# A change to a kernel

A Trainium2 kernel in Tile. Each change is traced through the code before it is run; then its result is given, and at the end why.

## The inputs

From the reference program:

~~~python
kernel_name = 'mk_conv_seq_d2_conv_nchw256_82dc86'
~~~

The reference program's inputs, by name, type and shape:

~~~text
x: float32 [2, 256, 64, 64]
L0_conv_conv_w: float32 [64, 256, 3, 3]
L0_conv_conv_b: float32 [64]
L0_conv_bn_gamma: float32 [64]
L0_conv_bn_beta: float32 [64]
L0_conv_bn_mean: float32 [64]
L0_conv_bn_var: float32 [64]
L0_conv_prelu_w: float32 [1]
L1_conv_g_w: float32 [128, 256]
L1_conv_g_b: float32 [128]
L1_conv_theta_w: float32 [128, 256]
L1_conv_theta_b: float32 [128]
L1_conv_phi_w: float32 [128, 256]
L1_conv_phi_b: float32 [128]
L1_conv_wf_w: float32 [1, 256]
L1_conv_wf_b: float32 [1]
L1_conv_wz_w: float32 [256, 128]
L1_conv_wz_b: float32 [256]
L1_conv_bn_gamma: float32 [256]
L1_conv_bn_beta: float32 [256]
L1_conv_bn_mean: float32 [256]
L1_conv_bn_var: float32 [256]
~~~

## The kernel

This version passes the check below. Parts that the changes do not touch are left out, as marked.

~~~python
from contextlib import ExitStack
import concourse.bass as bass
from concourse import mybir
from concourse.bass import ds, ts
from concourse.masks import make_identity
from concourse._compat import with_exitstack
F32 = mybir.dt.float32
BF16 = mybir.dt.bfloat16
I32 = mybir.dt.int32
U32 = mybir.dt.uint32
I16 = mybir.dt.int16
AF = mybir.ActivationFunctionType
ALU = mybir.AluOpType
AX = mybir.AxisListType
PSUM = bass.MemoryType.PSUM
DRAM = bass.MemoryType.DRAM
P = 128
HW = 64
N = HW * HW
CB = 512
NCB = N // CB
NT = N // P
CT = 2
CR = 64
CI = 128
G = 2
EPS = 1e-5
HALVINGS = 26
# ... lines 29 to 40 stand in the diff
    nc = tc.nc
    with ExitStack() as keep:
        flag = keep.enter_context(tc.tile_pool(name="flag", bufs=1))
        rows_i = flag.tile([1, 1], I32, name="rows_i")
        sparse_path(tc, a, out, rows_i)
        n = nc.values_load(
            rows_i[0:1, 0:1],
            min_val=0,
            max_val=1 << 16,
# ... lines 50 to 56 left out
class Beside:
    def __init__(self):
        self.pieces, self.now = [], 0.0
    def add(self, at, piece):
        self.pieces.append((at + self.now, piece))
        self.pieces.sort(key=lambda p: p[0])
    def step(self, dt):
        self.now += dt
        while self.pieces and self.pieces[0][0] <= self.now:
            self.pieces.pop(0)[1]()
    def rest(self):
        while self.pieces:
            self.pieces.pop(0)[1]()
@with_exitstack
def sparse_path(ctx: ExitStack, tc, a, out, rows_i):
    nc = tc.nc
    x = a["x"]
    B = x.shape[0]
    const = ctx.enter_context(tc.tile_pool(name="const", bufs=1))
    xpool = ctx.enter_context(tc.tile_pool(name="xpool", bufs=1))
    one = ctx.enter_context(tc.tile_pool(name="one", bufs=1))
    room = ctx.enter_context(tc.tile_pool(name="room", bufs=1))
    work = ctx.enter_context(tc.tile_pool(name="work", bufs=2))
    small = ctx.enter_context(tc.tile_pool(name="small", bufs=1))
    dram = ctx.enter_context(tc.tile_pool(name="dram", bufs=1, space=DRAM))
# ... lines 82 to 92 stand in the diff
        xv = x[b].rearrange("(k p) n -> p k n", p=P)
        for r0, r1 in PARTS:
            for kc in range(CT):
                cols = ds(r0 * HW, (r1 - r0) * HW)
                nc.sync.dma_start(out=x_sb[:, kc, cols], in_=xv[:, kc, cols])
        xs.append(x_sb)
    v1 = const.tile([P, 5, CT], F32, name="v1")
    nc.sync.dma_start(out=v1, in_=a["vec1"])
    vci = const.tile([P, 5], F32, name="vci")
    nc.sync.dma_start(out=vci, in_=a["vec_ci"])
    gw_sb = const.tile([P, CT, CG], F32, name="gw_sb")
    nc.sync.dma_start(out=gw_sb[:, :, 0:CI], in_=a["g_wt"].rearrange("(k p) o -> p k o", p=P))
    gb_sb = const.tile([P, CG], F32, name="gb_sb")
    nc.sync.dma_start(out=gb_sb[:, 0:CI], in_=a["g_b"].to_broadcast((P, CI)))
    wz_sb = const.tile([P, CT * P], F32, name="wz_sb")
    nc.sync.dma_start(out=wz_sb, in_=a["wz_wt"])
    tp = room.tile([P, 3, CT * P], F32, name="tp", tag="S6")
# ... lines 110 to 112 left out
    s1 = const.tile([P, CT], F32, name="s1")
    b1 = const.tile([P, CT], F32, name="b1")
    wb = tp[:, 2].rearrange("p (d o) -> p d o", d=2)
    wc = small.tile([P, CT, CI], F32, name="wc", tag="wc")
    def weights():
        nc.vector.tensor_scalar_add(s1, v1[:, 4, :], EPS)
        nc.scalar.activation(s1, s1, AF.Sqrt)
        nc.vector.reciprocal(s1, s1)
        nc.vector.tensor_mul(s1, s1, v1[:, 1, :])
        nc.vector.tensor_sub(b1, v1[:, 0, :], v1[:, 3, :])
        nc.vector.tensor_mul(b1, b1, s1)
        nc.vector.tensor_add(b1, b1, v1[:, 2, :])
        for d in range(2):
            nc.vector.tensor_copy(wb[:, d], vci[:, 2 + d : 3 + d].to_broadcast([P, CI]))
        for kc in range(CT):
            nc.vector.tensor_copy(wc[:, kc], b1[:, kc : kc + 1].to_broadcast([P, CI]))
    def weight_products():
        pw = ps_av.tile([P, 2, CT + 1], F32, name="pw", tag="av")
        for kc in range(CT):
            nc.tensor.matmul(pw[:, 0, kc : kc + 1], lhsT=ph_sb[:, ts(kc, P)], rhs=vci[:, 3:4], start=True, stop=True)
# ... lines 133 to 139 stand in the diff
        pc = ps_av.tile([P, CG], F32, name="pc", tag="av")
        for kc in range(CT):
            nc.tensor.matmul(pc, lhsT=wc[:, kc], rhs=gw_sb[:, kc], start=(kc == 0), stop=(kc == CT - 1))
# ... lines 143 to 149 stand in the diff
            u, v = us[:, 0, kc], us[:, 1, kc]
            nc.vector.tensor_add(v, w5[:, kc, :, 0], w5[:, kc, :, 2])
            nc.vector.tensor_add(u, v, w5[:, kc, :, 1])
            nc.vector.tensor_sub(v, v, w5[:, kc, :, 1])
        nc.vector.tensor_scalar_mul(us, us, 0.5)
    def taps(j, kc, dy):
        return us[:, j - 1, kc, dy] if j in (1, 2) else w5[:, kc, dy, j - j // 2]
    def combine(b, vs, part, engine, edge, between=lambda: None):
        r0, r1 = PARTS[part]
        xe = xs[b].rearrange("p k (h w d) -> p k h w d", w=HH, d=2)[:, :, r0:r1]
        x0, x1 = xe[:, :, :, :, 0], xe[:, :, :, :, 1]
        v = [t[:, :, r0:r1] for t in vs]
# ... lines 162 to 176 left out
    def pairs(b):
        return [room.tile([P, CT, HW, HH], F32, name=f"v{j}_{b}", tag=f"S{j}") for j in range(4)]
    def conv(b, vs, beside, ahead):
        e = room.tile([P, NCB, CB], F32, name=f"e_{b}", tag=f"S{4 + b}")
        R = CB // HW
        for jp in range(NCB // 2):
            ahead(jp)
            ps = ps_sim.tile([P, 4, R * HH], F32, name=f"cv_{b}_{jp}", tag="sim")
            for j in (0, 3, 1, 2):
                for i, (dy, kc) in enumerate((dy, kc) for dy in (1, 0, 2) for kc in range(CT)):
                    for h in range(2):
                        r = R * (2 * jp + h)
                        r0, r1 = max(r, 1 - dy), min(r + R, HW + 1 - dy)
                        nc.tensor.matmul(
                            ps[ts(h, CR), j, (r0 - r) * HH : (r1 - r) * HH],
                            lhsT=taps(j, kc, dy),
                            rhs=vs[j][:, kc, r0 + dy - 1 : r1 + dy - 1],
# ... lines 194 to 196 left out
                    beside.step(0.44)
            c = work.tile([P, 2, R * HH], F32, name=f"c_{b}_{jp}", tag="wa")
            nc.scalar.activation(c[:, 0], ps[:, 1], AF.Identity, bias=b0, scale=s0)
            nc.scalar.activation(c[:, 1], ps[:, 2], AF.Identity, scale=s0)
            y = work.tile([P, R * HH, 2], F32, name=f"y_{b}_{jp}", tag="wb")
# ... lines 202 to 206 left out
            t = work.tile([P, CB], F32, name=f"t_{b}_{jp}", tag="wa")
# ... lines 208 to 212 left out
    def thresholds(b, e, beside):
# ... lines 214 to 217 left out
            ps = ps_sim.tile([P, 2, 4, P], F32, name=f"tr_{b}_{jp}", tag="sim")
# ... lines 219 to 223 left out
            es = work.tile([P, 2, 4, CR], F32, name=f"es_{b}_{jp}", tag="wa")
# ... lines 225 to 227 left out
            sq = work.tile([P, 2, 4, CR], F32, name=f"sq_{b}_{jp}", tag="wb")
# ... lines 229 to 235 left out
        lim = small.tile([P, NT], F32, name=f"lim_{b}", tag="lim", bufs=2)
# ... lines 237 to 239 left out
        ps = ps_sim.tile([P, UN], F32, name=f"{name}_{b}_{q}", tag="sim")
# ... lines 241 to 263 left out
        nc.vector.tensor_tensor(tot, tot, lim.rearrange(two, d=2)[:, :, 0], ALU.is_le)
# ... lines 265 to 272 left out
    def listed(b, et, flag, got, beside, where):
        d = {}
        def counts():
            pp = ps_av.tile([P, 3, P], F32, name=f"pp_{b}", tag="av")
            nc.tensor.matmul(pp[:, 0, 0:NT], lhsT=tri, rhs=flag, start=True, stop=True)
            nc.tensor.matmul(pp[:, 1, 0:NT], lhsT=onesq, rhs=flag, start=True, stop=True)
            nc.tensor.transpose(pp[0:NT, 2], flag, ident)
            run = small.tile([P, NT], F32, name=f"run_{b}", tag="run")
            nc.vector.tensor_tensor_scan(run, onesq[:, 0:NT], pp[:, 1, 0:NT], 0.0, ALU.mult, ALU.add)
            nc.vector.tensor_scalar(left[:, b, 0:1], run[:, NT - 1 : NT], float(KB * P), None, ALU.is_gt)
            pos = small.tile([P, NT], F32, name=f"pos_{b}", tag="pos")
            nc.vector.tensor_sub(pos, run, pp[:, 1, 0:NT])
            nc.vector.tensor_add(pos, pos, pp[:, 0, 0:NT])
            keep = small.tile([NT, P], BF16, name=f"keep_{b}", tag="keep")
            nc.vector.tensor_scalar(keep, pp[0:NT, 2], -1.0, 2.0, ALU.mult, ALU.add)
            hi = small.tile([P, NT], F32, name=f"hi_{b}", tag="hi")
            nc.vector.tensor_scalar(hi, pos, float(P), None, ALU.is_ge)
            for k in range(2, KB):
                nc.vector.scalar_tensor_tensor(hi, pos, float(k * P), hi, ALU.is_ge, ALU.add)
            lo = small.tile([P, NT], F32, name=f"lo_{b}", tag="lo")
            nc.vector.scalar_tensor_tensor(lo, hi, -float(P), pos, ALU.mult, ALU.add)
            off = small.tile([P, NT], F32, name=f"off_{b}", tag="off")
            nc.vector.tensor_scalar(off, flag, -float(2 * N), float(2 * N), ALU.mult, ALU.add)
            nc.vector.tensor_add(lo, lo, off)
            om = room.tile([P, 2, N], BF16, name=f"om_{b}", tag="S6")
            ohl = om[:, 0].rearrange("p (t q) -> p t q", q=P)
            nc.vector.tensor_tensor(
                ohl,
                iota[:, None, :].to_broadcast([P, NT, P]),
                lo[:, :, None].to_broadcast([P, NT, P]),
                ALU.is_equal,
            )
            ohh = small.tile([P, NT, KB], F32, name=f"ohh_{b}", tag="ohh")
            nc.vector.tensor_tensor(
                ohh,
                iota[:, None, 0:KB].to_broadcast([P, NT, KB]),
                hi[:, :, None].to_broadcast([P, NT, KB]),
                ALU.is_equal,
            )
            val = small.tile([P, NT, 3, KB], BF16, name=f"val_{b}", tag="val")
            nc.vector.tensor_mul(val[:, :, 0], ohh, iota[:, 0:NT, None].to_broadcast([P, NT, KB]))
            nc.vector.tensor_scalar(val[:, :, 1], ohh, lane, None, ALU.mult)
            nc.vector.tensor_copy(val[:, :, 2], ohh)
            d.update(ohl=ohl, val=val, keep=keep, mask=om[:, 1])
        def keeping():
            kd = dram.tile([1, N], BF16, name=f"kd_{b}")
            nc.sync.dma_start(out=kd.rearrange("o (t p) -> (o t) p", p=P), in_=d["keep"])
            mask = d["mask"]
            nc.sync.dma_start(out=mask, in_=kd.to_broadcast((P, N)))
            got["mask"] = mask
        def numbers():
            ohl, val = d["ohl"], d["val"]
            pj = ps_av.tile([P, 3, KB], F32, name=f"pj_{b}", tag="av")
            for t in range(NT):
                nc.tensor.matmul(pj, lhsT=ohl[:, t], rhs=val[:, t], start=(t == 0), stop=(t == NT - 1))
            lst = small.tile([P, 3, KB], F32, name=f"lst_{b}", tag="lst")
            nc.vector.tensor_copy(lst, pj)
            row = small.tile([P, KB], F32, name=f"row_{b}", tag="row")
# ... lines 331 to 337 stand in the diff
                nc.gpsimd.indirect_dma_start(out=eb[:, k, 0], out_offset=None, in_=et, in_offset=at)
            for k in range(KB):
                at = bass.IndirectOffsetOnAxis(ap=idx[:, k : k + 1], axis=0)
                nc.gpsimd.indirect_dma_start(
                    out=xb[:, k],
                    out_offset=None,
                    in_=a["xt"].rearrange("b n c -> (b n) c"),
                    in_offset=at,
                    element_offset=b * N * CT * P,
                )
            d.update(lst=lst, xb=xb, eb=eb)
            keeping()
        def columns():
            xb, eb = d["xb"], d["eb"]
            nc.scalar.copy(eb[:, :, 1], eb[:, :, 0])
            pe = ps_av.tile([P, KB, P], F32, name=f"pe_{b}", tag="av")
            for k in range(KB):
                nc.tensor.transpose(pe[:, k], eb[:, k].rearrange("p d c -> p (d c)"), ident)
            ec = one.tile([P, KB, P], F32, name=f"ec_{b}", tag="ec")
            nc.scalar.copy(ec, pe)
            for k in range(KB):
                nc.scalar.mul(xb[:, k], xb[:, k], d["lst"][:, 2, k : k + 1])
            got.update(xb=xb, ec=ec)
        beside.add(where, counts)
        beside.add(where + 11.0, numbers)
        beside.add(where + 28.0, columns)
    def doubled(b, got, beside, at, gap):
        def part(ct, q):
            held = small.tile([P, 1], F32, name=f"held_{b}_{ct}_{q}", tag="held")
            nc.gpsimd.tensor_copy(held, beside.mark)
            xq = xs[b][:, ct, ts(q, UN)]
            nc.gpsimd.tensor_tensor(out=xq, in0=xq, in1=got["mask"][:, ts(q, UN)], op=ALU.mult)
        for q in range(NU):
            for ct in range(CT):
                beside.add(at + (CT * q + ct) * gap, lambda ct=ct, q=q: part(ct, q))
    def rows(b, e, got, beside, pace):
        mq = one.tile([P, KB, NU * 8], F32, name=f"mq_{b}", tag="mq")
        m8 = small.tile([P, KB, 8], F32, name=f"m8_{b}", tag="m8")
        zs = [room.tile([P, N], F32, name=f"z_{b}_{k}", tag=f"S{k}") for k in range(KB)]
        got.update(zs=zs)
        nbs = {}
        def one_unit(k, q):
            ps = unit(b, e, f"rw{k}", lambda h: got["ec"][ts(h, CR), k], q)
            nc.scalar.copy(zs[k][:, ts(q, UN)], ps)
            nc.vector.max(mq[:, k, ts(q, 8)], zs[k][:, ts(q, UN)])
        def threshold(k):
            nc.vector.max(m8[:, k], mq[:, k])
            z8 = small.tile([P, 8], F32, name=f"z8_{b}_{k}", tag="z8", bufs=2)
# ... lines 386 to 389 left out
            tau = small.tile([P, 1], F32, name=f"tau_{b}_{k}", tag="tau", bufs=2)
            nc.vector.tensor_reduce(tau, cs, AX.X, ALU.max)
            nc.vector.tensor_tensor(left[:, b, 1 + k : 2 + k], z8[:, 7:8], tau, ALU.is_gt)
            nb = small.tile([P, 1], F32, name=f"nb_{b}_{k}", tag="nb", bufs=4)
            nc.vector.scalar_tensor_tensor(nb, tau, -1.0, m8[:, k, 0:1], ALU.mult, ALU.subtract)
            nbs[k] = nb
        def relu(k, q):
            z = zs[k][:, ts(q, UN)]
            if q % 2 == 0:
                nc.scalar.activation(z, z, AF.Relu, bias=nbs[k])
            else:
                nc.vector.tensor_scalar(z, z, nbs[k], 0.0, ALU.add, ALU.max)
        for k in range(KB):
            for q in range(NU):
                beside.add((k * NU + q) * pace, lambda k=k, q=q: one_unit(k, q))
            beside.add((k + 1) * NU * pace, lambda k=k: threshold(k))
            for q in range(NU):
                beside.add(((k + 1) * NU + q) * pace + 0.3, lambda k=k, q=q: relu(k, q))
    def attend(b, got, beside):
        xb, zs = got["xb"], got["zs"]
        for j in range(NCB):
            ps = ps_sim.tile([P, CT, CB], F32, name=f"av_{b}_{j}", tag="sim")
            for ct in range(CT):
                for k in range(KB):
                    nc.tensor.matmul(
                        ps[:, ct],
                        lhsT=xb[:, k, ts(ct, P)],
                        rhs=zs[k][:, ts(j, CB)],
                        start=(k == 0),
                        stop=(k == KB - 1),
                    )
                beside.step(3.6)
            for ct in range(CT):
                dst = xs[b][:, ct, ts(j, CB)]
                nc.vector.scalar_tensor_tensor(dst, ps[:, ct], b1[:, ct : ct + 1], dst, ALU.add, ALU.add)
            beside.mark = dst[:, 0:1]
    def project(b, ga, m0, m1):
        ps = ps_av.tile([P, 3, CG], F32, name=f"g_{b}_{m0}", tag="av")
        for m in range(m0, m1):
            for kc in range(CT):
                nc.tensor.matmul(
                    ps[:, m - m0],
                    lhsT=xs[b][:, kc, ts(m, P)],
                    rhs=gw_sb[:, kc, :],
                    start=(kc == 0),
                    stop=(kc == CT - 1),
                )
# ... lines 437 to 456 stand in the diff
                nc.tensor.matmul(d[ct], lhsT=wz_sb[:, ts(ct, P)], rhs=d["yT"], start=True, stop=True)
        def summed():
            for ct in range(CT):
# ... lines 460 to 628 stand in the diff
                for h in range(2):
                    nc.tensor.matmul(
# ... lines 631 to 646 stand in the diff
        nc.gpsimd.tensor_scalar_mul(out, x, f)
    got = [{}, {}]
    beside = Beside()
    v = pairs(0)
    combine(0, v, 0, nc.vector, on_dve, tap_sums)
    s0 = const.tile([P, 1], F32, name="s0")
    b0 = const.tile([P, 1], F32, name="b0")
    nc.vector.tensor_scalar_add(s0, v0[:, 4:5], EPS)
    nc.scalar.activation(s0, s0, AF.Sqrt)
# ... lines 656 to 664 left out
    ident = const.tile([P, P], F32, name="ident")
    make_identity(nc, ident)
    onesq = const.tile([P, P], F32, name="onesq")
    nc.vector.memset(onesq, 1.0)
    tri = const.tile([P, P], F32, name="tri")
    nc.gpsimd.affine_select(
        out=tri, in_=onesq, pattern=[[1, P]], compare_op=ALU.is_gt, fill=0.0, base=0, channel_multiplier=-1
    )
    def counted(name, n, by_partition):
        t = const.tile([P, n], I32, name=f"{name}_i")
# ... lines 675 to 682 left out
    lane = as_f32("lane", counted("lane", 1, True), 1)
    low = const.tile([P, P], F32, name="low")
    nc.gpsimd.affine_select(
        out=low, in_=onesq, pattern=[[-1, P]], compare_op=ALU.is_gt, fill=0.0, base=0, channel_multiplier=1
# ... lines 687 to 690 left out
    left = const.tile([P, B, 1 + KB], F32, name="left")
    last = len(PARTS) - 1
    e0 = conv(0, v, beside, lambda jp: combine(0, v, jp + 1, nc.vector, on_dve) if 0 < jp < last else None)
    beside.rest()
    v = pairs(1)
    t0 = thresholds(0, e0, beside)
    nc.gpsimd.tensor_copy(small.tile([P, 1], F32, name="held", tag="held"), t0[3][:, 0:1])
# ... lines 698 to 702 left out
    flag = survey(0, e0, *t0[1:], beside)
    listed(0, t0[0], flag, got[0], beside, 3.0)
    e1 = conv(1, v, beside, lambda jp: None)
    beside.rest()
    rows(0, e0, got[0], beside, 3.6)
    doubled(0, got[0], beside, 25.0, 8.0)
    t1 = thresholds(1, e1, beside)
    flag = survey(1, e1, *t1[1:], beside)
    beside.rest()
    listed(1, t1[0], flag, got[1], beside, 3.0)
    doubled(1, got[1], beside, 28.0, 6.0)
# ... lines 714 to 729 stand in the diff
        pf, lhsT=onesq[:, 0:1], rhs=left.rearrange("p b k -> p (b k)"), start=True, stop=True
    )
    rows_f = small.tile([1, 1], F32, name="rows_f", tag="rows")
    nc.vector.tensor_reduce(rows_f, pf, AX.X, ALU.add)
    nc.vector.tensor_copy(rows_i, rows_f)
@with_exitstack
def dense_path(
    ctx: ExitStack,
    tc,
    x: bass.AP,
    conv_w: bass.AP,
    vec0: bass.AP,
    g_wt: bass.AP,
    g_b: bass.AP,
    theta_w: bass.AP,
    phi_w: bass.AP,
    vec_ci: bass.AP,
    wz_wt: bass.AP,
    vec1: bass.AP,
    out: bass.AP,
):
    nc = tc.nc
    B = x.shape[0]
    const = ctx.enter_context(tc.tile_pool(name="const", bufs=1))
    xpool = ctx.enter_context(tc.tile_pool(name="xpool", bufs=2))
    one = ctx.enter_context(tc.tile_pool(name="one", bufs=1))
    big = ctx.enter_context(tc.tile_pool(name="big", bufs=4))
    work = ctx.enter_context(tc.tile_pool(name="work", bufs=2))
    small = ctx.enter_context(tc.tile_pool(name="small", bufs=3))
    ps_sim = ctx.enter_context(tc.tile_pool(name="ps_sim", bufs=2, space=PSUM))
    ps_av = ctx.enter_context(tc.tile_pool(name="ps_av", bufs=3, space=PSUM))
    ps_fl = ctx.enter_context(tc.tile_pool(name="ps_fl", bufs=1, space=PSUM))
    w_sb = const.tile([P, CT, 9, 2, CR], F32, name="w_sb")
    for kc in range(CT):
        for d in range(2):
            nc.gpsimd.dma_start(out=w_sb[:, kc, :, d, :], in_=conv_w[ts(kc, P)])
# ... lines 766 to 771 left out
    gw_sb = const.tile([P, CT, CI + 1], F32, name="gw_sb")
    nc.gpsimd.dma_start(out=gw_sb[:, :, 0:CI], in_=g_wt.rearrange("(k p) o -> p k o", p=P))
    gb_sb = const.tile([P, CI + 1], F32, name="gb_sb")
    nc.gpsimd.dma_start(out=gb_sb[:, 0:CI], in_=g_b.to_broadcast((P, CI)))
# ... lines 776 to 779 left out
    wz_sb = const.tile([P, CT * P], F32, name="wz_sb")
# ... lines 781 to 789 left out
    ident = const.tile([P, P], F32, name="ident")
# ... lines 791 to 806 left out
    s1 = const.tile([P, CT], F32, name="s1")
# ... lines 808 to 819 left out
    wa = const.tile([P, CT, P], F32, name="wa")
    for kc in range(CT):
        pw = ps_av.tile([P, CB], F32, name=f"pw_{kc}", tag="av")
        nc.tensor.matmul(pw[:, 0:P], lhsT=th_sb[:, ts(kc, P)], rhs=wtb, start=True, stop=True)
        nc.vector.tensor_copy(wa[:, kc, :], pw[:, 0:P])
        pp = ps_av.tile([P, CB], F32, name=f"pp_{kc}", tag="av")
# ... lines 826 to 831 left out
    def conv(b):
        x4 = xs[b].rearrange("p k (h w) -> p k h w", w=HW)
        e = one.tile([P, N], F32, name=f"e_{b}", tag="e")
        R = CB // HW
        taps = [(1, 1)] + [(dy, dx) for dy in range(3) for dx in range(3) if (dy, dx) != (1, 1)]
        for j in range(NCB):
            ps = ps_av.tile([P, CB], F32, name=f"cv_{b}_{j}", tag="av")
            p3 = ps.rearrange("p (h w) -> p h w", w=HW)
            steps = [(kc, dy, dx) for dy, dx in taps for kc in range(CT)]
            for i, (kc, dy, dx) in enumerate(steps):
                r0, r1 = max(R * j, 1 - dy), min(R * j + R, HW + 1 - dy)
                c0, c1 = max(0, 1 - dx), min(HW, HW + 1 - dx)
# ... lines 844 to 850 left out
            y = work.tile([P, CB], F32, name=f"y_{b}_{j}", tag="wa")
            nc.scalar.activation(y, ps, AF.Identity, bias=b0, scale=s0)
            t = work.tile([P, CB], F32, name=f"t_{b}_{j}", tag="wb")
# ... lines 854 to 859 left out
            ps = ps_av.tile([P, 2, CT, P], F32, name=f"tr_{b}_{i}", tag="av")
# ... lines 861 to 871 left out
            ps = ps_sim.tile([P, 2 * CB], F32, name=f"si_{b}_{i}_{q}", tag="sim")
# ... lines 873 to 911 left out
    def search(b, g, z, ntau):
# ... lines 913 to 918 left out
        def tangent(at, root, f, tag):
            nat = small.tile([P, G], F32, name=f"nat{tag}_{b}_{g}", tag="nat", bufs=1)
            cnt = small.tile([P, G], F32, name=f"cnt{tag}_{b}_{g}", tag="cnt", bufs=1)
# ... lines 922 to 945 left out
    def attend(b, xT, g, p, steps):
        for c in steps:
            ct, j = c % CT, c // CT
            ps = ps_av.tile([P, CB], F32, name=f"av_{b}_{g}_{c}", tag="av")
# ... lines 950 to 957 left out
            dst = xs[b][:, ct, ts(j, CB)]
# ... lines 959 to 987 left out
    def layer1(b):
        x_sb = xs[b]
        ov = out[b].rearrange("(k p) n -> p k n", p=P)
        ga = one.tile([P, NT, CI + 1], F32, name=f"ga_{b}", tag="xT")
        ab = one.tile([P, N], F32, name=f"ab_{b}", tag="e")
        for j in range(NCB):
            ps = ps_av.tile([P, CB], F32, name=f"a_{b}_{j}", tag="av")
# ... lines 995 to 1000 left out
            ps = ps_av.tile([P, CB], F32, name=f"g_{b}_{m}", tag="av")
# ... lines 1002 to 1010 left out
        QB = 2 * CB
        for q in range(N // QB):
            py = ps_sim.tile([P, QB], F32, name=f"py_{b}_{q}", tag="sim")
# ... lines 1014 to 1029 left out
            for h in range(2):
                yT = work.tile([P, CB], F32, name=f"yT_{b}_{q}_{h}", tag="wa")
                nc.scalar.activation(yT, py[:, ts(h, CB)], AF.Identity, scale=1.0 / N)
                for ct in range(CT):
                    pz = ps_av.tile([P, CB], F32, name=f"pz_{b}_{q}_{h}_{ct}", tag="av")
                    nc.tensor.matmul(pz, lhsT=wz_sb[:, ts(ct, P)], rhs=yT, start=True, stop=True)
                    w = work.tile([P, CB], F32, name=f"w_{b}_{q}_{h}_{ct}", tag="wb")
# ... lines 1037 to 1039 left out
                    cols = ds(q * QB + h * CB, CB)
# ... lines 1041 to 1045 left out
def kernel(**inputs):
# ... lines 1047 to 1051 left out
    Bn, C, H, W = a["x"].shape
# ... lines 1053 to 1082 left out
~~~

## The check

Each version is built for the chip and then run in the instruction-level simulator with its race detector on. The run must end, and the outputs must be finite and agree with the reference within bounds. A version can fail by a data race, a semaphore race, a deadlock, NaN or inf, wrong values, a read of memory that it has not written, or a refusal by the build. The simulator fills memory that was never written with NaN and refuses most reads of bytes that still belong to an earlier tile. Tile gives a tile its slot at its first write; tiles of one tag take their slots in the order in which the code first writes them, while other ready work may be reordered; a deadlock over slots is found when the kernel is built.

## Change 1, to the kernel above

~~~diff
--- before.py
+++ after.py
@@ -29,12 +29,14 @@
 KB = 4
 UN = 2 * CB
 NU = N // UN
+TINY = 2.0**-100
+STEEP = 2.0**40
 SLACK = 2.0**-8
 SLACK_REL = 2.0**-14
-CG = CI + 2
+CG = CI + 3
 CS = 2 * CI + 1
-TW = N // P
-TH = TW // 2
+TH = 16
+NR = 16
 HH = HW // 2
 PARTS = [(0, 17), (17, 33), (33, 49), (49, 64)]
 def both_layers(tc, a, out):
@@ -82,11 +84,13 @@
     ps_sim = ctx.enter_context(tc.tile_pool(name="ps_sim", bufs=3, space=PSUM))
     ps_av = ctx.enter_context(tc.tile_pool(name="ps_av", bufs=2, space=PSUM))
     ctx.enter_context(tc.manual_schedule())
-    w_sb = const.tile([P, CT, 9, CR], F32, name="w_sb")
+    wu = one.tile([P, CT * 15, CR], F32, name="wu", tag="wu")
+    w_sb = wu[:, 0 : CT * 9].rearrange("p (k t) o -> p k t o", k=CT)
     for kc in range(CT):
         nc.scalar.dma_start(out=w_sb[:, kc], in_=a["conv_w"][ts(kc, P)])
     v0 = const.tile([P, 6], F32, name="v0")
     nc.scalar.dma_start(out=v0, in_=a["vec0"])
+    xbs = one.tile([P, B, KB, CT * P], F32, name="xbs", tag="xb")
     xs = []
     for b in range(B):
         x_sb = xpool.tile([P, CT, N], F32, name=f"x_{b}")
@@ -133,7 +137,9 @@
             nc.tensor.matmul(pw[:, 1, kc : kc + 1], lhsT=th_sb[:, ts(kc, P)], rhs=vci[:, 2:3], start=True, stop=True)
         nc.tensor.matmul(pw[:, 0, CT : CT + 1], lhsT=wb[:, 0], rhs=vci[:, 0:1], start=True, stop=False)
         nc.tensor.matmul(pw[:, 0, CT : CT + 1], lhsT=wb[:, 1], rhs=vci[:, 1:2], start=False, stop=True)
-        nc.vector.tensor_copy(gw_sb[:, :, CI:CG], pw[:, :, 0:CT].rearrange("p d k -> p k d"))
+        nc.vector.tensor_copy(gw_sb[:, :, CI], pw[:, 0, 0:CT])
+        nc.vector.tensor_copy(gw_sb[:, :, CI + 1], pw[:, 0, 0:CT])
+        nc.vector.tensor_copy(gw_sb[:, :, CI + 2], pw[:, 1, 0:CT])
         nc.vector.tensor_add(gb_sb[:, CI : CI + 1], pw[:, 0, CT : CT + 1], vci[:, 4:5])
         nc.vector.memset(gb_sb[:, CI + 1 : CG], 0.0)
     def weight_biases():
@@ -143,7 +149,7 @@
         nc.vector.tensor_sub(gb_sb, gb_sb, pc)
     def slot(j, h):
         return j // 2 if j % 2 == h else NCB // 2 + j // 2
-    us = const.tile([P, 2, CT, 3, CR], F32, name="us")
+    us = wu[:, CT * 9 :].rearrange("p (d k y) o -> p d k y o", d=2, k=CT)
     w5 = w_sb.rearrange("p k (y x) o -> p k y x o", x=3)
     def tap_sums():
         for kc in range(CT):
@@ -331,7 +337,7 @@
             nc.vector.scalar_tensor_tensor(row, lst[:, 0], float(P), lst[:, 1], ALU.mult, ALU.add)
             idx = small.tile([P, KB], U32, name=f"idx_{b}", tag="idx")
             nc.vector.tensor_copy(idx, row)
-            xb = one.tile([P, KB, CT * P], F32, name=f"xb_{b}")
+            xb = xbs[:, b]
             eb = work.tile([P, KB, 2, CR], F32, name=f"eb_{b}", tag="wb")
             for k in range(KB):
                 at = bass.IndirectOffsetOnAxis(ap=idx[:, k : k + 1], axis=0)
@@ -437,20 +443,20 @@
         nc.vector.tensor_add(
             ga[:, m0:m1], ps[:, 0 : m1 - m0], gb_sb[:, None, :].to_broadcast([P, m1 - m0, CG])
         )
-    def spread(b, ga, c, dst, t0, nt):
-        pt = ps_av.tile([P, P], F32, name=f"pt_{b}_{c}_{t0}", tag="av")
-        nc.tensor.transpose(pt[0:nt], ga[:, t0 : t0 + nt, c], ident)
-        row = small.tile([NT, P], F32, name=f"row{c}_{b}_{t0}", tag="rowt", bufs=2)
+    def spread(name, column, dst, t0, nt):
+        pt = ps_av.tile([P, P], F32, name=f"pt_{name}_{t0}", tag="av")
+        nc.tensor.transpose(pt[0:nt], column[:, t0 : t0 + nt], ident)
+        row = work.tile([NT, P], F32, name=f"row_{name}_{t0}", tag="wb")
         nc.scalar.copy(row[0:nt], pt[0:nt])
-        rd = dram.tile([1, nt * P], F32, name=f"rd{c}_{b}_{t0}")
+        rd = dram.tile([1, nt * P], F32, name=f"rd_{name}_{t0}")
         nc.sync.dma_start(out=rd.rearrange("o (t p) -> (o t) p", p=P), in_=row[0:nt])
         nc.sync.dma_start(out=dst[:, ds(t0 * P, nt * P)], in_=rd.to_broadcast((P, nt * P)))
-    def finish(b, cols, source, beside, at, gap):
+    def finish(b, cols, scaled, beside, at, gap):
         ov = out[b].rearrange("(k p) n -> p k n", p=P)
         d = {}
-        def scaled():
+        def source():
             d["yT"] = work.tile([P, CB], F32, name=f"yT_{b}_{cols.start}", tag="wa")
-            nc.scalar.activation(d["yT"], source(), AF.Identity, scale=1.0 / N)
+            scaled(d["yT"])
         def product():
             for ct in range(CT):
                 d[ct] = ps_av.tile([P, CB], F32, name=f"pz_{b}_{ct}_{cols.start}", tag="av")
@@ -460,169 +466,169 @@
                 xc = xs[b][:, ct, cols]
                 nc.vector.scalar_tensor_tensor(xc, d[ct], s1[:, ct : ct + 1], xc, ALU.mult, ALU.add)
                 nc.sync.dma_start(out=ov[:, ct, cols], in_=xc)
-        beside.add(at, scaled)
+        beside.add(at, source)
         beside.add(at + gap, product)
         beside.add(at + 2.0 * gap, summed)
-    def by_rank(b, ga, beside):
-        d = {}
-        def start():
-            d["bb"] = room.tile([P, N], F32, name=f"bb_{b}", tag="S4")
-            spread(b, ga, CI, d["bb"], 0, NT)
-            d["na"] = small.tile([P, NT], F32, name=f"na_{b}", tag="na")
-            nc.vector.tensor_scalar_mul(d["na"], ga[:, :, CI + 1], -1.0)
-            d["junk"] = room.tile([P, N], F32, name=f"junk_{b}", tag="S5")
-            d["cnt"] = small.tile([P, NT, 3], F32, name=f"cnt_{b}", tag="cnt")
-            nc.vector.memset(d["cnt"][:, 0], 0.0)
-            d["rank"] = small.tile([P, NT], U32, name=f"rank_{b}", tag="rank")
-            d["sg"] = dram.tile([N, CI + 1], F32, name=f"sg_{b}")
-            d["tb"] = dram.tile([N + 1, CS], F32, name=f"tb_{b}")
-            zero = small.tile([1, CS], F32, name=f"zero_{b}", tag="zero")
+    class Ranked:
+        def __init__(self, b, ga, R, at):
+            self.b, self.ga, self.R, self.at = b, ga, R, at
+            self.key = ga[:, 0:R, CI + 1]
+        def keys(self):
+            b, R, ga = self.b, self.R, self.ga
+            t = small.tile([P, 4, R], F32, name=f"keys_{b}", tag=f"keys{b}")
+            nc.vector.tensor_scalar(t[:, 0], ga[:, 0:R, CI], 0.0, TINY, ALU.abs_max, ALU.is_lt)
+            nc.vector.scalar_tensor_tensor(t[:, 0], t[:, 0], 2.0 * TINY, ga[:, 0:R, CI], ALU.mult, ALU.add)
+            for d, bits in ((1, 3), (2, 1), (3, 2)):
+                nc.vector.tensor_scalar(
+                    t[:, d].bitcast(I32), t[:, 0].bitcast(I32), -4, bits, ALU.bitwise_and, ALU.bitwise_or
+                )
+            nc.vector.tensor_copy(self.key, t[:, 3])
+            self.bound = small.tile([P, 2, R], F32, name=f"bound_{b}", tag=f"bound{b}")
+            nc.vector.tensor_tensor(self.bound[:, 0], t[:, 1], t[:, 2], ALU.min)
+            nc.vector.tensor_tensor(self.bound[:, 1], t[:, 1], t[:, 2], ALU.max)
+            nc.vector.tensor_scalar_mul(self.bound, self.bound, -STEEP)
+            self.kb = self.at("kb", [P, R * P], F32)
+            spread(f"k{b}", self.key, self.kb, 0, R)
+            self.junk = self.at("junk", [P, 2, R * P], BF16)
+            self.cnt = small.tile([P, R, 3], F32, name=f"cnt_{b}", tag=f"cnt{b}")
+            nc.vector.memset(self.cnt[:, 0, 0:1], 0.0)
+            self.rank = small.tile([P, R], U32, name=f"rank_{b}", tag=f"rank{b}")
+            self.sg = dram.tile([R * P, CI + 2], F32, name=f"sg_{b}")
+            self.tb = dram.tile([R * P + 1, CS], F32, name=f"tb_{b}")
+            zero = work.tile([1, CS], F32, name=f"zero_{b}", tag="wb")
             nc.gpsimd.memset(zero, 0.0)
-            nc.sync.dma_start(out=d["tb"][0:1], in_=zero)
-        def rank(t):
-            bb, junk, cnt = d["bb"], d["junk"], d["cnt"]
-            bt = ga[:, t, CI : CI + 1]
-            if t > 0:
-                nc.vector.tensor_scalar(
-                    junk[:, 0 : t * P], bb[:, 0 : t * P], bt, None, ALU.is_ge, ALU.add, accum_out=cnt[:, t, 0:1]
-                )
-            nc.vector.tensor_scalar(
-                junk[:, t * P : N], bb[:, t * P : N], bt, None, ALU.is_gt, ALU.add, accum_out=cnt[:, t, 1:2]
-            )
-            nc.vector.scalar_tensor_tensor(
-                junk[:, ts(t, P)], bb[:, ts(t, P)], bt, low, ALU.is_equal, ALU.mult, accum_out=cnt[:, t, 2:3]
-            )
-            rk = small.tile([P, 1], F32, name=f"rk_{b}_{t}", tag="rk", bufs=2)
-            nc.vector.tensor_reduce(rk, cnt[:, t], AX.X, ALU.add)
-            nc.vector.tensor_copy(d["rank"][:, t : t + 1], rk)
-            nc.gpsimd.indirect_dma_start(
-                out=d["sg"],
-                out_offset=bass.IndirectOffsetOnAxis(ap=d["rank"][:, t : t + 1], axis=0),
-                in_=ga[:, t, 0 : CI + 1],
-                in_offset=None,
-            )
-        def sorted_in():
-            sv = d["sg"].rearrange("(p t) c -> p t c", p=P)
-            d["tab"] = [room.tile([P, TH, CS], F32, name=f"tab_{b}_{h}", tag=f"S{4 + 2 * h}") for h in range(2)]
-            for h in range(2):
-                nc.sync.dma_start(out=d["tab"][h][:, :, 0 : CI + 1], in_=sv[:, ts(h, TH)])
-            nxt = small.tile([P, 1], F32, name=f"nxt_{b}", tag="nxt")
-            nc.vector.memset(nxt, -3.0e38)
-            nc.sync.dma_start(out=nxt[0 : P - 1], in_=sv[1:P, 0, CI : CI + 1])
-            d["nxt"] = nxt
-        def spread_a():
-            d["ab"] = room.tile([P, N], F32, name=f"ab_{b}", tag="S3")
-            spread(b, ga, CI + 1, d["ab"], 0, NT)
-        def products(h):
-            tab = d["tab"][h]
+            nc.sync.dma_start(out=self.tb[0:1], in_=zero)
+            self.a = small.tile([P, 2, NT], F32, name=f"a_{b}", tag=f"a{b}")
+        def turn(self):
+            nc.vector.tensor_copy(self.a[:, 0], self.ga[:, :, CI + 2])
+            nc.vector.tensor_scalar_mul(self.a[:, 1], self.a[:, 0], -1.0)
+        def above(self, t, on_act):
+            kb, cnt = self.kb, self.cnt
+            n = self.R * P
+            for d, (c0, c1) in enumerate(((0, t * P), (t * P, n))):
+                if c0 == c1:
+                    continue
+                if on_act:
+                    nc.scalar.activation(
+                        self.junk[:, 0, c0:c1], kb[:, c0:c1], AF.Sign, scale=STEEP,
+                        bias=self.bound[:, d, t : t + 1], accum_out=cnt[:, t, d : d + 1],
+                    )
+                else:
+                    nc.vector.tensor_scalar(
+                        self.junk[:, 1, c0:c1], kb[:, c0:c1], self.key[:, t : t + 1], None,
+                        (ALU.is_ge, ALU.is_gt)[d], ALU.add, accum_out=cnt[:, t, d : d + 1],
+                    )
+        def place(self, t, nt, on_act):
+            b, cnt = self.b, self.cnt
+            for u in range(t, t + nt):
+                nc.vector.scalar_tensor_tensor(
+                    self.junk[:, 1, ts(u, P)], self.kb[:, ts(u, P)], self.key[:, u : u + 1], low,
+                    ALU.is_equal, ALU.mult, accum_out=cnt[:, u, 2:3],
+                )
+            rk = small.tile([P, nt], F32, name=f"rk_{b}_{t}", tag="rk", bufs=2)
+            nc.vector.tensor_reduce(rk, cnt[:, t : t + nt, 0:2], AX.X, ALU.add)
+            if on_act:
+                nc.vector.tensor_scalar(rk, rk, 0.5, 0.5 * self.R * P, ALU.mult, ALU.add)
+            nc.vector.tensor_tensor(self.rank[:, t : t + nt], rk, cnt[:, t : t + nt, 2], ALU.add)
+            for u in range(t, t + nt):
+                nc.gpsimd.indirect_dma_start(
+                    out=self.sg,
+                    out_offset=bass.IndirectOffsetOnAxis(ap=self.rank[:, u : u + 1], axis=0),
+                    in_=self.ga[:, u, 0 : CI + 2],
+                    in_offset=None,
+                )
+        def load(self):
+            b, R = self.b, self.R
+            sv = self.sg.rearrange("(p t) c -> p t c", p=P)
+            self.tab = [self.at(f"tab{h}", [P, TH, CS], F32) for h in range(R // TH)]
+            for h in range(R // TH):
+                nc.sync.dma_start(out=self.tab[h][:, :, 0 : CI + 2], in_=sv[:, ts(h, TH)])
+            self.nxt = small.tile([P, 1], F32, name=f"nxt_{b}", tag="nxt")
+            nc.vector.memset(self.nxt, -3.0e38)
+            nc.sync.dma_start(out=self.nxt[0 : P - 1], in_=sv[1:P, 0, CI + 1 : CI + 2])
+        def products(self, h):
+            b, R, tab = self.b, self.R, self.tab[h]
             if h == 0:
-                d["kr"] = small.tile([P, TW + 2], F32, name=f"kr_{b}", tag="kr")
-                nc.vector.memset(d["kr"][:, TW : TW + 1], 1.0)
-                nc.vector.tensor_scalar_mul(d["kr"][:, TW + 1 : TW + 2], lane, float(TW))
-            nc.vector.tensor_copy(d["kr"][:, ts(h, TH)], tab[:, :, CI])
+                self.kr = small.tile([P, R + 2], F32, name=f"kr_{b}", tag=f"kr{b}")
+                nc.vector.memset(self.kr[:, R : R + 1], 1.0)
+                nc.vector.tensor_scalar_mul(self.kr[:, R + 1 : R + 2], lane, float(R))
+            nc.vector.tensor_copy(self.kr[:, ts(h, TH)], tab[:, :, CI + 1])
             nc.vector.tensor_mul(
                 tab[:, :, CI + 1 : CS], tab[:, :, 0:CI], tab[:, :, CI : CI + 1].to_broadcast([P, TH, CI])
             )
-        def at(t):
-            return d["tab"][t // TH][:, t % TH]
-        def sums(t0, t1):
+        def sums(self, t0, t1):
+            at = lambda t: self.tab[t // TH][:, t % TH]
             for t in range(max(1, t0), t1):
                 nc.vector.tensor_add(at(t), at(t), at(t - 1))
-        def before():
-            d["po"] = ps_av.tile([P, CB], F32, name=f"po_{b}", tag="av")
-            nc.tensor.matmul(d["po"][:, 0:CS], lhsT=tri, rhs=at(TW - 1), start=True, stop=True)
-            tv = d["tb"][1 : N + 1].rearrange("(p t) c -> p t c", p=P)
-            for h in range(2):
+        def before(self):
+            R = self.R
+            po = ps_av.tile([P, CB], F32, name=f"po_{self.b}", tag="av")
+            nc.tensor.matmul(po[:, 0:CS], lhsT=tri, rhs=self.tab[-1][:, TH - 1], start=True, stop=True)
+            tv = self.tb[1 : R * P + 1].rearrange("(p t) c -> p t c", p=P)
+            for h in range(R // TH):
                 nc.vector.tensor_add(
-                    d["tab"][h], d["tab"][h], d["po"][:, None, 0:CS].to_broadcast([P, TH, CS])
-                )
-                nc.sync.dma_start(out=tv[:, ts(h, TH)], in_=d["tab"][h])
-        def segments():
-            oh = room.tile([P, N], F32, name=f"oh_{b}", tag="S5")
-            lim = small.tile([P, 2], F32, name=f"lims_{b}", tag="lims")
-            nc.vector.tensor_scalar_mul(lim[:, 0:1], d["kr"][:, 0:1], -1.0)
-            nc.vector.tensor_scalar_mul(lim[:, 1:2], d["nxt"], -1.0)
-            nc.vector.tensor_scalar(oh, d["ab"], lim[:, 0:1], None, ALU.is_gt)
-            nc.vector.scalar_tensor_tensor(oh, d["ab"], lim[:, 1:2], oh, ALU.is_le, ALU.mult)
-            d["oh"] = oh
-            d["k"] = small.tile([P, NT], U32, name=f"k_{b}", tag="k")
-        def places(i):
-            pk = ps_av.tile([P, 8, TW + 2], F32, name=f"pk_{b}_{i}", tag="av")
-            for t in range(8):
-                nc.tensor.matmul(
-                    pk[:, t], lhsT=d["oh"][:, ts(8 * i + t, P)], rhs=d["kr"], start=True, stop=True
-                )
-            above = work.tile([P, 8, TW], F32, name=f"above_{b}_{i}", tag="wa")
-            nc.vector.tensor_tensor(
-                above, pk[:, :, 0:TW], d["na"][:, ts(i, 8), None].to_broadcast([P, 8, TW]), ALU.is_gt
+                    self.tab[h], self.tab[h], po[:, None, 0:CS].to_broadcast([P, TH, CS])
+                )
+                nc.sync.dma_start(out=tv[:, ts(h, TH)], in_=self.tab[h])
+        def limits(self):
+            self.lim = small.tile([P, 2], F32, name=f"lims_{self.b}", tag=f"lims{self.b}")
+            nc.vector.tensor_scalar_mul(self.lim[:, 0:1], self.kr[:, 0:1], -1.0)
+            nc.vector.tensor_scalar_mul(self.lim[:, 1:2], self.nxt, -1.0)
+            self.k = small.tile([P, NT], U32, name=f"k_{self.b}", tag=f"k{self.b}")
+        def segments(self, i, ab):
+            self.oh = work.tile([P, CB], F32, name=f"oh_{self.b}_{i}", tag="wb")
+            nc.vector.tensor_scalar(self.oh, ab[:, ts(i, CB)], self.lim[:, 0:1], None, ALU.is_gt)
+            nc.vector.scalar_tensor_tensor(
+                self.oh, ab[:, ts(i, CB)], self.lim[:, 1:2], self.oh, ALU.is_le, ALU.mult
             )
-            kf = small.tile([P, 8], F32, name=f"kf_{b}_{i}", tag="kf")
+        def places(self, i):
+            b, R = self.b, self.R
+            self.pk = ps_av.tile([P, 4, R + 2], F32, name=f"pk_{b}_{i}", tag="av")
+            for t in range(4):
+                nc.tensor.matmul(self.pk[:, t], lhsT=self.oh[:, ts(t, P)], rhs=self.kr, start=True, stop=True)
+        def counts(self, i):
+            b, R, pk = self.b, self.R, self.pk
+            above = small.tile([P, 4, R], F32, name=f"above_{b}_{i}", tag="ohh")
+            na = self.a[:, 1, ts(i, 4), None].to_broadcast([P, 4, R])
+            nc.vector.tensor_tensor(above, pk[:, :, 0:R], na, ALU.is_gt)
+            kf = small.tile([P, 4], F32, name=f"kf_{b}_{i}", tag="kf", bufs=2)
             nc.vector.tensor_reduce(kf, above, AX.X, ALU.add)
-            nc.vector.tensor_mul(kf, kf, pk[:, :, TW])
-            nc.vector.tensor_tensor(d["k"][:, ts(i, 8)], kf, pk[:, :, TW + 1], ALU.add)
-        def fetch(t):
+            nc.vector.tensor_mul(kf, kf, pk[:, :, R])
+            nc.vector.tensor_tensor(self.k[:, ts(i, 4)], kf, pk[:, :, R + 1], ALU.add)
+        def fetch(self, t):
             if t == 0:
-                d["r"] = room.tile([P, TH, CS], F32, name=f"r_{b}", tag="S5")
+                self.r = self.at("r", [P, TH, CS], F32)
             nc.gpsimd.indirect_dma_start(
-                out=d["r"][:, t % TH],
+                out=self.r[:, t % TH],
                 out_offset=None,
-                in_=d["tb"],
-                in_offset=bass.IndirectOffsetOnAxis(ap=d["k"][:, t : t + 1], axis=0),
+                in_=self.tb,
+                in_offset=bass.IndirectOffsetOnAxis(ap=self.k[:, t : t + 1], axis=0),
             )
-        def taken(i, at, gap):
+        def taken(self, i, beside, at, gap, rest=None):
+            b, r, d = self.b, self.r, {}
             def lines():
                 for t in range(4 * i, 4 * i + 4):
-                    r = d["r"][:, t % TH]
+                    rt = r[:, t % TH]
                     nc.vector.scalar_tensor_tensor(
-                        r[:, 0:CI], r[:, 0:CI], acol[:, t : t + 1], r[:, CI + 1 : CS], ALU.mult, ALU.add
+                        rt[:, 0:CI], rt[:, 0:CI], self.a[:, 0, t : t + 1], rt[:, CI + 1 : CS], ALU.mult, ALU.add
                     )
             def turned():
-                d[i] = ps_av.tile([P, 4, P], F32, name=f"py_{b}_{i}", tag="av")
+                d["ps"] = ps_av.tile([P, 4, P], F32, name=f"yr_{b}_{i}", tag="av")
                 for t in range(4 * i, 4 * i + 4):
-                    nc.tensor.transpose(d[i][:, t % 4], d["r"][:, t % TH, 0:CI], ident)
+                    nc.tensor.transpose(d["ps"][:, t % 4], r[:, t % TH, 0:CI], ident)
+            def scaled(yT):
+                ps = d["ps"].rearrange("p t c -> p (t c)")
+                if rest is None:
+                    nc.scalar.activation(yT, ps, AF.Identity, scale=1.0 / N)
+                else:
+                    nc.vector.scalar_tensor_tensor(yT, ps, 1.0 / N, rest(i), ALU.mult, ALU.add)
             beside.add(at, lines)
             beside.add(at + gap, turned)
-            finish(b, ds(i * CB, CB), lambda: d[i].rearrange("p t c -> p (t c)"), beside, at + 2.0 * gap, gap)
-        acol = small.tile([P, NT], F32, name=f"acol_{b}", tag="acol")
-        early = 7
-        beside.add(3.6, start)
-        beside.add(4.0, lambda: nc.vector.tensor_copy(acol, ga[:, :, CI + 1]))
-        for t in range(early):
-            beside.add(15.0 + 5.9 * t, lambda t=t: rank(t))
-        t1 = 61.0 + 18.0
-        beside.add(t1, spread_a)
-        for t in range(early, NT):
-            beside.add(t1 + 5.4 * (t - early), lambda t=t: rank(t))
-        t1 += 5.4 * (NT - early) + 2.0
-        beside.add(t1, sorted_in)
-        beside.add(t1 + 9.0, lambda: products(0))
-        beside.add(t1 + 12.0, lambda: products(1))
-        beside.add(t1 + 15.0, segments)
-        for i in range(8):
-            beside.add(t1 + 17.0 + 0.8 * i, lambda i=i: sums(4 * i, 4 * i + 4))
-        for i in range(4):
-            beside.add(t1 + 27.0 + 2.5 * i, lambda i=i: places(i))
-        beside.add(t1 + 28.0, before)
-        t1 += 40.0
-        for t in range(TH):
-            beside.add(t1, lambda t=t: fetch(t))
-        for i in range(8):
-            beside.add(t1 + 8.0 + 5.0 * i, lambda i=i, t1=t1: taken(i, 0.0, 2.5))
-            if i < 4:
-                for t in range(4):
-                    beside.add(t1 + 13.0 + 5.0 * i, lambda t=TH + 4 * i + t: fetch(t))
-    def by_pairs(b, ga, beside):
-        ab = room.tile([P, N], F32, name=f"ab_{b}", tag="S1")
-        for i in range(NU):
-            for m in range(8 * i, 8 * i + 8, 3):
-                project(b, ga, m, min(m + 3, 8 * i + 8))
-                beside.step(1.5)
-            if i > 0:
-                spread(b, ga, CI + 1, ab, 8 * (i - 1), 8)
-        f = room.tile([P, 4, UN], F32, name=f"f_{b}", tag="S2")
+            finish(b, ds(i * CB, CB), scaled, beside, at + 2.0 * gap, gap)
+    def by_pairs(ab, ga, f, rest, beside):
         for q in range(NU):
-            py = ps_sim.tile([P, UN], F32, name=f"py_{b}_{q}", tag="sim")
-            for m in range(NT):
+            py = ps_sim.tile([P, UN], F32, name=f"py_{q}", tag="sim")
+            for m in range(NR, NT):
                 nc.scalar.activation(
                     f[:, m % 4, :], ab[:, ts(q, UN)], AF.Relu, bias=ga[:, m, CI : CI + 1]
                 )
@@ -631,16 +637,11 @@
                         py[:, ts(h, CB)],
                         lhsT=ga[:, m, 0:CI],
                         rhs=f[:, m % 4, ts(h, CB)],
-                        start=(m == 0),
+                        start=(m == NR),
                         stop=(m == NT - 1),
                     )
-                if q == 0 and m == 3:
-                    spread(b, ga, CI + 1, ab, 8 * (NU - 1), 8)
                 beside.step(1.75)
-            for h in range(2):
-                finish(
-                    b, ds(q * UN + h * CB, CB), lambda h=h, py=py: py[:, ts(h, CB)], beside, 5.0 + 12.0 * h, 3.5
-                )
+            nc.scalar.activation(rest()[:, ts(q, UN)], py, AF.Identity, scale=1.0 / N)
     def on_dve(out, x, f):
         nc.vector.tensor_scalar_mul(out, x, f)
     def on_pool(out, x, f):
@@ -714,16 +715,97 @@
     attend(0, got[0], beside)
     beside.rest()
     rows(1, e1, got[1], beside, 1.6)
+    rooms = [
+        {"kb": "S4", "tab0": "S4", "tab1": "S6", "r": "S3", "junk": "S5"},
+        {"kb": "wu", "tab0": "S4", "r": "S6", "junk": "xb"},
+    ]
+    def at(b):
+        def tile(name, shape, dtype):
+            tag = rooms[b][name]
+            return (room if tag[0] == "S" else one).tile(shape, dtype, name=f"{name}_{b}", tag=tag)
+        return tile
     ga0 = room.tile([P, NT, CG], F32, name="ga_0", tag="S6")
+    r0 = Ranked(0, ga0, NT, at(0))
     for m in range(0, NT, 3):
         beside.step(2.4)
         project(0, ga0, m, min(m + 3, NT))
     beside.rest()
-    by_rank(0, ga0, beside)
+    def ranks(r, t0, pace, kinds):
+        t, now = 0, [t0, t0]
+        for on_act in kinds:
+            def go(t=t, on_act=on_act):
+                for u in (t, t + 1):
+                    r.above(u, on_act)
+            beside.add(now[on_act], go)
+            now[on_act] += 2 * pace[on_act]
+            beside.add(now[on_act], lambda t=t, on_act=on_act: r.place(t, 2, on_act))
+            t += 2
+        return max(now)
+    ab = [None, None]
+    def spread_a(b, ga, tag, tiles):
+        if ab[b] is None:
+            ab[b] = room.tile([P, N], F32, name=f"ab_{b}", tag=tag)
+        spread(f"a{b}", ga[:, :, CI + 2], ab[b], *tiles)
+    def chain(r, b, t, places_first, rest=None):
+        H = r.R // TH
+        beside.add(t, r.load)
+        t += 9.0
+        for h in range(H):
+            beside.add(t + 2.5 * h, lambda h=h: r.products(h))
+        t += 2.5 * H
+        beside.add(t, r.limits)
+        def summing(t):
+            for i in range(r.R // 4):
+                beside.add(t + 1.8 * i, lambda i=i: r.sums(4 * i, 4 * i + 4))
+            t += 1.8 * (r.R // 4) + 1.0
+            beside.add(t, r.before)
+            return t + 5.0 * H
+        def placing(t):
+            for i in range(8):
+                beside.add(t + 2.0 * i, lambda i=i: r.segments(i, ab[b]))
+                beside.add(t + 2.0 * i + 1.8, lambda i=i: r.places(i))
+                beside.add(t + 2.0 * i + 3.6, lambda i=i: r.counts(i))
+            return t + 17.0
+        t += 0.2
+        t = summing(placing(t)) + 8.0 if places_first else placing(summing(t))
+        for i in range(4):
+            for u in range(4 * i, 4 * i + 4):
+                beside.add(t + 4.0 * i, lambda u=u: r.fetch(u))
+        t += 10.0
+        for i in range(8):
+            beside.add(t + 4.5 * i, lambda i=i, t=t: r.taken(i, beside, 0.0, 2.5, rest))
+            if i < 4:
+                for u in range(TH + 4 * i, TH + 4 * i + 4):
+                    beside.add(t + 4.5 * i + 2.4, lambda u=u: r.fetch(u))
+    D, A = False, True
+    beside.add(1.0, r0.keys)
+    beside.add(1.2, r0.turn)
+    end = ranks(r0, 12.0, {D: 6.0, A: 4.0}, [A, D, A, A, D, A, D, A, A, D, A, D, A, A, D, A])
+    beside.add(62.0, lambda: spread_a(0, ga0, "S3", (0, NT)))
+    chain(r0, 0, max(end, 62.0 + 26.0), False)
     beside.step(0.0)
     attend(1, got[1], beside)
     ga1 = room.tile([P, NT, CG], F32, name="ga_1", tag="S0")
-    by_pairs(1, ga1, beside)
+    r1 = Ranked(1, ga1, NR, at(1))
+    for m in range(0, NT, 3):
+        project(1, ga1, m, min(m + 3, NT))
+        beside.step(2.6)
+        for i in range(1, NU):
+            if 8 * i <= m < 8 * i + 3:
+                spread_a(1, ga1, "S1", (8 * (i - 1), 8))
+        if NR + 2 <= m < NR + 5:
+            r1.keys()
+    spread_a(1, ga1, "S1", (8 * (NU - 1), 8))
+    beside.add(0.5, r1.turn)
+    f = room.tile([P, 4, UN], F32, name="f", tag="S2")
+    rests = []
+    def rest():
+        if not rests:
+            rests.append(room.tile([P, N], F32, name="rest", tag="S5"))
+        return rests[0]
+    end = ranks(r1, 10.0, {D: 4.0, A: 4.0}, [D, A] * (NR // 4))
+    chain(r1, 1, end, False, lambda i: rest()[:, ts(i, CB)])
+    by_pairs(ab[1], ga1, f, rest, beside)
     beside.rest()
     pf = ps_av.tile([1, B * (1 + KB)], F32, name="pf", tag="av")
     nc.tensor.matmul(
~~~

### Trace

1. The diff in order.
 - Constants: `CG = CI + 3`, `TH = 16`, `NR = 16`, `TINY`, `STEEP`.
 - `w_sb` and `us` become views of `wu` (tag "wu"); both `xb` become slices of `xbs` (tag "xb").
 - `gw_sb` fills columns CI, CI+1, CI+2 separately.
 - `spread` takes a column and puts its row in work tag "wb"; `finish` takes a writer for `yT`.
 - Class `Ranked` replaces `by_rank`: keys, two-engine counts, table, lookup.
 - `by_pairs` covers tiles 16 to 31 and adds its result through `rest` (S5).
 - The driver sets new times and new room tags.

2. Columns. Does every column have a writer before it is read? `gw_sb` gets 128, 129 and 130 from `pw`, and `gb_sb` gets CI, then `CI + 1 : CG` zeroed. `ga` is 131 wide. `keys` reads column 128 and writes column 129; `turn` reads column 130. The `project` tile is 3*131*4 = 1572 bytes, inside a 2 KiB bank. In the table, `products` copies column CI+1 into `kr` before `tab[:, :, CI + 1 : CS]` is overwritten, both on VectorE in that order. Closed.

3. Count on ScalarE. Does the sign sum give a rank? Keys end in bits 10, bounds in 01 and 11, so no argument is zero; the minimum serves `is_ge`, the maximum `is_gt`. At t = 0 the empty range is skipped and `memset(self.cnt[:, 0, 0:1], 0.0)` supplies its count. For n = 4096, above minus below, times 0.5 plus 2048, is the number above. `TINY` keeps keys away from zero, and one ulp at 2^-100 times 2^40 is still normal. The Trainium skill says the affine is one fused multiply-add with single rounding. `junk` is bf16 but holds only ±1, 0 and 1, while `cnt` is F32. The integer masks stay exact if the immediates are raw patterns, as the skill states for bit-vector mode. The count holds.

4. Space. "wu" is 7680 bytes, raised to 8192 by `kb_1` (2048*4). "xb" is 8192, and `junk_1` is 2*2048*2 = 8192. S0 and S6 grow 128 bytes, S3 grows 64 and S5 shrinks 64. The "rowt" and "zero" tags go, about 2 KiB, against about 1.9 KiB of new small tiles. Growth is under 1 KiB, and the total cannot be formed from the printed lines.

5. Room tags, with time zero at the add of `r0.keys`. `attend(1)` steps 16 times 3.6, to 57.6; eleven projects bring 86.2; `by_pairs` steps 1.75, to 198.2. The D list is 6 pairs of 12, ending at 84; the A list is 10 pairs of 8, ending at 92. `load` at 92 follows the last `place` by insertion order, so `kb_0` is finished before `tab0` in S4, and `ga_0` before `tab1` in S6. `ab_0` at 62 follows the end of z_3 in S3. `rest` in S5 is first written at 114.2, after `junk_0` ends at 92. r0 has `before` at 121.6; r1 loads into S4 at 128.2. These lifetimes nest.

6. Lookup of r0. `summing` starts at 106.2, `before` is at 121.6 and placing begins at 131.6. Is `oh` or `pk` replaced early? `segments(i+1)` at 2i+2.0 follows `places(i)` at 2i+1.8; `places(i+1)` at 2i+3.8 follows `counts(i)` at 2i+3.6. Fetches start at 148.6, before `counts(7)` at 149.2, but fetches 0 to 3 use only columns 0 to 3 of `k`. `ab_0` was last read at 145.6, so `r_0` may take S3. Closed.

7. PSUM tag "av", two slots. Could PE wait for a slot that VectorE frees only after something PE does later? Around 167: live are `yr` for i = 1 and `pk` for i = 6. Product 0 (167.2) needs both, freed by source 1 on ScalarE (168.2) and counts 6 on VectorE (168.7); neither depends on later PE work. `pk` for i = 7 (168.9) needs summed 0 (169.7), which precedes counts 7 (170.7) on VectorE. No cycle here.

8. Refill of `r`. It holds 16 rows, so tile 16+4i+u overwrites row 4i+u. Is every read of the first tile issued before the refill? At T = 158.6 + 4.5i, `beside.add(t + 4.5 * i, ... r.taken(i, beside, 0.0, 2.5, rest))`. The refill is at `t + 4.5 * i + 2.4`, that is T + 2.4, set when the chain was built. `taken` adds at run time: `beside.add(at, lines)` at now and `beside.add(at + gap, turned)` at now + 2.5.

9. Run i = 0. Ticks are 86.2 + 1.75k: 157.95, 159.70, 161.45, 163.20. `taken(0)` (158.6) pops at 159.70; lines get 159.70 and run in the same step; turned gets 162.2. The refill has 161.0 and pops at tick 161.45. Turned pops at 163.20. So fetches 16 to 19 are issued before the transposes of rows 0 to 3.

10. Middle and last. i = 1: T = 163.1, popped at 163.20, refill 165.5, turned 165.7. i = 3: T = 172.1, popped at 173.70, refill 174.5, turned 176.2. In general now is at least T when a step pops `taken`, so turned is at T + 2.5 or later and the refill at T + 2.4; `pieces.sort` always puts the refill first. All four fall before 198.2, so `rest()` and its frozen clock do not intervene. In the removed code the refill was T + 5.0 and turned at most T + 4.25.

11. What is then read? The dependency tracker follows program order: lines, then the refill, then `nc.tensor.transpose(d["ps"][:, t % 4], r[:, t % TH, 0:CI], ident)`. The waits make the transpose see the refilled row: initialised, ordered, finite. It holds raw table sums of tiles 16 to 31, not `r*a + product` of tiles 0 to 15. That is no race and no unwritten read, but output columns 0 to 2047 of batch 0 get another tile's unscaled sums.

12. The r1 chain has the same offsets: its `taken` at 180.1 meets the same order while stepping, so early columns of batch 1 suffer too.

13. Weighing. The refill order is certain on every schedule and gives finite wrong numbers over half of one image. A builder objection to the bf16 `junk` or the bit masks would come sooner but is only possible. The forecast is wrong values.

Verdict before the run: it gives wrong values (chance of passing: 6 in 100).

### Result

The version deadlocked.

~~~text
DeadlockException: Deadlock detected!
Tile yT_1_1024_4242 (needed by I-4243, InstTensorScalarPtr from kernel.py::624) is waiting for a slot of tag 'wa' of pool 'work' (bufs=2); all of that tag's slots are held by yT_0_3072_4196, yT_1_512_4194.
Tile pz_1_1_512_4231 (needed by I-4232, InstMatmult from kernel.py::463) is waiting for a slot of tag 'av' of pool 'ps_av' (bufs=2); all of that tag's slots are held by pz_1_0_512_4229, yr_1_2_4217.
If the tiles on a line above must be live at the same time, raise bufs= for their tag or give some of them another tag.
  line 1161, in kernel: with tile.TileContext(nc) as tc:
~~~

## Trying a fix

The message closes a cycle. `pz_1_1_512` waits for an "av" slot, both held by `pz_1_0_512` and `yr_1_2`. Only the source of block 2 frees `yr_1_2`; it writes `yT_1_1024`, whose "wa" slots are held by `yT_0_3072` and `yT_1_512`. The second product matmul, I-4232, is needed to free `yT_1_512`. With gap 2.5 and blocks about 4.5 apart, `turned` of block 2 precedes `product` of block 1, which precedes the next source: three live "av" tiles for two slots. The change set off the cycle by running two `taken` chains together. A repair must leave neither `yr` nor `pz` live between pieces. Steps 8 to 12 also hold: the refill at T + 2.4 precedes `turned`, so transposing at once mends that too.

~~~diff
--- before.py
+++ after.py
@@ -462,6 +462,4 @@
                 d[ct] = ps_av.tile([P, CB], F32, name=f"pz_{b}_{ct}_{cols.start}", tag="av")
                 nc.tensor.matmul(d[ct], lhsT=wz_sb[:, ts(ct, P)], rhs=d["yT"], start=True, stop=True)
-        def summed():
-            for ct in range(CT):
                 xc = xs[b][:, ct, cols]
                 nc.vector.scalar_tensor_tensor(xc, d[ct], s1[:, ct : ct + 1], xc, ALU.mult, ALU.add)
@@ -469,5 +467,4 @@
         beside.add(at, source)
         beside.add(at + gap, product)
-        beside.add(at + 2.0 * gap, summed)
     class Ranked:
         def __init__(self, b, ga, R, at):
@@ -618,4 +615,5 @@
                     nc.tensor.transpose(d["ps"][:, t % 4], r[:, t % TH, 0:CI], ident)
             def scaled(yT):
+                turned()
                 ps = d["ps"].rearrange("p t c -> p (t c)")
                 if rest is None:
@@ -624,6 +622,5 @@
                     nc.vector.scalar_tensor_tensor(yT, ps, 1.0 / N, rest(i), ALU.mult, ALU.add)
             beside.add(at, lines)
-            beside.add(at + gap, turned)
-            finish(b, ds(i * CB, CB), scaled, beside, at + 2.0 * gap, gap)
+            finish(b, ds(i * CB, CB), scaled, beside, at, gap)
     def by_pairs(ab, ga, f, rest, beside):
         for q in range(NU):
~~~

Each `yr` and `pz` now ends in the piece that starts it, so beside one `pk` a slot remains. Each chain keeps at most one `yT`, also during `rest()`, which fits "wa". Lines and transposes run within 1.75 of T, before the refill at T + 2.4. No tile is added, so space is unchanged. The remaining risk is a hidden fault in the key bit masks or the Sign counts, which the deadlocked build never ran; passing is more likely than not. Chance of passing: 77 in 100.

The patched version was refused by the build.

~~~text
DOES NOT COMPILE: (TensorScalarPtr: I-2732)Source Kernel "kernel:"File "kernel.py",line 476 [INTERNAL_ERROR] [NCC_IXCG864] ISA check failed
 6# 0x00005619F2E4B59B in bin/walrus_driver
[cut]
~~~

### A second try, on top of the first

The deadlock is gone and the build now gets as far as code generation, where a fault that it hid shows. The report is cut, but names a TensorScalarPtr, I-2732, at kernel.py line 476, with a failed ISA check. The first patch removed three lines above `Ranked`. Counted from the diff, line 476 is then `nc.vector.tensor_scalar(t[:, 0], ga[:, 0:R, CI], 0.0, TINY, ALU.abs_max, ALU.is_lt)`, first in `keys`. Its shape, dtype and strided input are ordinary, and the next line reads the same input. What sets it apart from the printed instructions of the passing kernel is `ALU.abs_max` with `ALU.is_lt`; the refused encoding is likely that pair, probably `abs_max`. The repair must mark keys near zero with comparisons already used: above -TINY, and at most TINY.

~~~diff
--- before.py
+++ after.py
@@ -474,5 +474,6 @@
             b, R, ga = self.b, self.R, self.ga
             t = small.tile([P, 4, R], F32, name=f"keys_{b}", tag=f"keys{b}")
-            nc.vector.tensor_scalar(t[:, 0], ga[:, 0:R, CI], 0.0, TINY, ALU.abs_max, ALU.is_lt)
+            nc.vector.tensor_scalar(t[:, 0], ga[:, 0:R, CI], -TINY, None, ALU.is_gt)
+            nc.vector.scalar_tensor_tensor(t[:, 0], ga[:, 0:R, CI], TINY, t[:, 0], ALU.is_le, ALU.mult)
             nc.vector.scalar_tensor_tensor(t[:, 0], t[:, 0], 2.0 * TINY, ga[:, 0:R, CI], ALU.mult, ALU.add)
             for d, bits in ((1, 3), (2, 1), (3, 2)):
~~~

The product of the two comparisons is 1 exactly for keys above -TINY and up to TINY, so adding 2 * TINY still keeps every key off zero. Both instruction forms resemble ones in the passing kernel, and no tile is added. The report stops at one instruction, so the bitwise `tensor_scalar` three lines on, with immediates -4 and `bits`, may be refused next or mask wrongly. That remains the main risk, with success somewhat likelier. Chance of passing: 66 in 100.

The patched version passed the check.

The pass confirms that build and simulation accept the patched kernel, which was not run on a chip; no run tested the refill order alone or isolated the refused operation. The patch cures the deadlock. It gives up the gaps between lines, transposes and scaling, and between the products and their sums. The first try's "A repair must leave neither `yr` nor `pz` live between pieces" is too strong: by the message, taking `pz` out of "av" would also break this cycle.

## Why change 1 failed

By the message, a first write waits until a slot of its tag is free. The try leaves two edges out. Image 0's product, which would free its `yT`, is written behind the waiting matmul on TensorE. The sum that would free `pz_1_0_512` is written behind the waiting source of block 2 on VectorE. Before the change only image 0 gave `finish` transposed tiles in "av"; image 1 gave it a "sim" tile.

Two further rules apply: a read written after a refill gets the refilled rows, and code generation refuses an operation that fails its ISA check.

On a chip. The build stops while the instructions are being ordered, so no program exists and nothing reaches a chip.

The trace in hindsight. Step 7 went wrong. It asked the right question, tested one moment, "Around 167", and ended "No cycle here". At 167 image 1 was still in its `places`, so only image 0 was using `finish`. The "wa" slots were never counted. Step 12 noted image 1's `taken` at 180.1 but rechecked only the refill. Image 0's lookups start at 158.6 + 4.5i, up to 190.1, so the chains overlap. `taken(1)` of image 1 and `taken(6)` of image 0 both pop at 185.95, image 1 first, and `taken(2)` of image 1 pops at 189.45. Its `turned` falls at 191.95, the two products at 193.45 and its source at 194.45: there the cycle closes.

The refill fault of steps 8 to 12 stands in the failing version's code but never ran. The patched version lacks it, because the source piece does the transposes in the step that pops `taken`, ahead of the refill. Step 11's "unscaled" means not multiplied by a; `1.0 / N` still applies.

Step 3 took the key arithmetic as settled and did not ask whether the `abs_max` instruction could be encoded. Step 13 suspected the bf16 `junk` and the bit masks, which the patched version keeps and passes with. It also ranked wrong values above failures that the build meets first.

To carry over. When a second chain is made to use the same tags as the first, list the holders of every shared tag at each first write during the overlap of the chains. Check that some holder's release does not depend on the waiting instruction, whether through the order on an engine, through data or through a wait for a slot of another tag.
